# A change to a kernel

A Trainium2 kernel in Tile for eight cores. Each change is traced through the code before it is run; then its result is given, and at the end why.

## The inputs

From the reference program:

~~~python
kernel_name = 'mk_seq_preln_d1_jaxref_r4_b1bb38'
~~~

The reference program's inputs, by name, type and shape, before any split over the cores:

~~~text
L0_attn_q_x: bfloat16 [4, 2048, 256]
L0_attn_ln1_w: bfloat16 [256]
L0_attn_ln1_b: bfloat16 [256]
L0_attn_wq: bfloat16 [256, 256]
L0_attn_bq: bfloat16 [256]
L0_attn_wk: bfloat16 [256, 256]
L0_attn_bk: bfloat16 [256]
L0_attn_wv: bfloat16 [256, 256]
L0_attn_bv: bfloat16 [256]
L0_attn_wo: bfloat16 [256, 256]
L0_attn_bo: bfloat16 [256]
L0_attn_ln2_w: bfloat16 [256]
L0_attn_ln2_b: bfloat16 [256]
L0_attn_fc_w: bfloat16 [256, 1024]
L0_attn_fc_b: bfloat16 [1024]
L0_attn_proj_w: bfloat16 [1024, 256]
L0_attn_proj_b: bfloat16 [256]
L0_ffn_gate_w: bfloat16 [8, 256]
L0_ffn_gate_b: bfloat16 [8]
L0_ffn_expert_w: bfloat16 [8, 256, 256]
L0_ffn_expert_b: bfloat16 [8, 256]
~~~

## The kernel

This version passes the check below.

~~~python
import numpy as np
import concourse.bass as bass
from concourse import mybir
BF = mybir.dt.bfloat16
F32 = mybir.dt.float32
U32 = mybir.dt.uint32
ALU = mybir.AluOpType
ACTF = mybir.ActivationFunctionType
AX = mybir.AxisListType
PE = mybir.EngineType.PE
NB = 4
NR = 8
TOK = 256
EPS = 1e-5
BIG = float(2.0 ** 120)
def input_shard_spec():
    return {"L0_attn_q_x": (None, ("core_a", "core_b", "hbm"), None)}
def _pattern():
    pat = np.zeros((128, 2, 8), np.float32)
    for p in range(128):
        b = p % 32 - 16
        if 0 <= b < 8:
            pat[p, 1, b] = 1.0
            pat[p, 0, :] = -BIG
            pat[p, 0, b] = 0.0
    return pat
def kernel(tc, ins, outs):
    nc = tc.nc
    g = {k.replace("L0_", ""): v for k, v in ins.items()}
    x_d = g["attn_q_x"]
    out_d = outs[0]
    V, S, P, T = nc.vector, nc.scalar, nc.gpsimd, nc.tensor
    ident_d = nc.inline_tensor(np.eye(128, dtype=np.float32), name="ident_c")
    pat_d = nc.inline_tensor(_pattern().reshape(128, 16), name="pat_c")
    fT_dram = [nc.dram_tensor(f"fT_s{b}", [4, 128, TOK], BF) for b in range(NB)]
    v_dram = [nc.dram_tensor(f"v_s{b}", [16, 8, 32, 17], BF) for b in range(NB)]
    a_dram = [nc.dram_tensor(f"a_s{b}", [16, 8, 32, 16], BF) for b in range(NB)]
    with (
        tc.sbuf_pool(name="const", bufs=1) as cp,
        tc.sbuf_pool(name="work", bufs=3) as wp,
        tc.sbuf_pool(name="keep", bufs=1) as kp,
        tc.psum_pool(name="ps", bufs=8) as pp,
    ):
        def psum(dt=F32):
            return pp.tile([128, 512 if dt == F32 else 1024], dt, name="ps", tag="ps")
        Y = nc.sync
        xs = [kp.tile([128, 2, 256], BF, name=f"x{b}") for b in range(NB)]
        def load_x(b):
            Y.dma_start(out=xs[b][:], in_=x_d[b, :, :].rearrange("(p t) d -> p t d", t=2))
        identf = cp.tile([128, 128], F32, name="identf")
        pat32 = cp.tile([128, 2, 8], F32, name="pat32")
        wq_s = cp.tile([128, 2, 3, 256], BF, name="wqkv_raw")
        def col(eng, name, k):
            t = cp.tile([128, k], BF, name=name + "_col")
            eng.dma_start(out=t[:], in_=g[name][:].rearrange("(k p) -> p k", p=128))
            return t
        load_x(0)
        S.dma_start(out=pat32[:], in_=pat_d[:, :].rearrange("p (a b) -> p a b", a=2))
        ln1w = col(P, "attn_ln1_w", 2)
        S.dma_start(out=identf[:], in_=ident_d[:, :])
        S.dma_start(out=wq_s[:, :, 0, :], in_=g["attn_wq"][:, :].rearrange("(k p) n -> p k n", p=128))
        load_x(1)
        S.dma_start(out=wq_s[:, :, 1, :], in_=g["attn_wk"][:, :].rearrange("(k p) n -> p k n", p=128))
        ln1b = col(P, "attn_ln1_b", 2)
        Y.dma_start(out=wq_s[:, :, 2, :], in_=g["attn_wv"][:, :].rearrange("(k p) n -> p k n", p=128))
        load_x(2)
        brow = cp.tile([1, 3, 256], BF, name="brow")
        for i, n in enumerate(("bq", "bk", "bv")):
            Y.dma_start(out=brow[:, i, :], in_=g["attn_" + n][:].unsqueeze(0))
        load_x(3)
        pb_bc = cp.tile([128, 256], BF, name="pb_bc")
        P.dma_start(out=pb_bc[:], in_=g["attn_proj_b"][:].partition_broadcast(128))
        wo = cp.tile([128, 2, 256], BF, name="wo")
        Y.dma_start(out=wo[:], in_=g["attn_wo"][:, :].rearrange("(k p) n -> p k n", p=128))
        bo = cp.tile([128, 256], BF, name="bo")
        V.memset(bo[:], 0.0)
        Y.dma_start(out=bo[0:1, :], in_=g["attn_bo"][:].unsqueeze(0))
        ln2w = col(P, "attn_ln2_w", 2)
        ln2b = col(P, "attn_ln2_b", 2)
        fcb = col(P, "attn_fc_b", 8)
        fc_raw = cp.tile([128, 2, 1024], BF, name="fc_raw")
        Y.dma_start(out=fc_raw[:], in_=g["attn_fc_w"][:, :].rearrange("(k p) n -> p k n", p=128))
        pj = cp.tile([128, 8, 256], BF, name="pj")
        ew = cp.tile([128, 8, 2, 256], BF, name="ew_raw")
        gw = cp.tile([8, 256], BF, name="gw")
        gb = cp.tile([1, 8], BF, name="gb")
        eb = cp.tile([128, 8, 256], BF, name="eb")
        P.memset(eb[:], 0.0)
        def late_loads():
            Y.dma_start(out=pj[:], in_=g["attn_proj_w"][:, :].rearrange("(k p) n -> p k n", p=128))
            Y.dma_start(out=gw[:], in_=g["ffn_gate_w"][:, :])
            Y.dma_start(out=gb[:], in_=g["ffn_gate_b"][:].unsqueeze(0))
            Y.dma_start(out=eb[0:1], in_=g["ffn_expert_b"][:, :].unsqueeze(0))
            Y.dma_start(out=ew[:], in_=g["ffn_expert_w"][:, :, :].rearrange("e (k p) d -> p e k d", p=128))
        ones_row = cp.tile([128, 256], BF, name="ones_row")
        V.memset(ones_row[:], 0.0)
        V.memset(ones_row[0:1, :], 1.0)
        ones32 = cp.tile([1, 128], F32, name="ones32")
        V.memset(ones32[:], 1.0)
        neg1 = cp.tile([128, 1], F32, name="neg1")
        V.memset(neg1[:], -1.0)
        expo = cp.tile([128, 4], F32, name="expo")
        V.memset(expo[:, 0:2], -0.5)
        V.memset(expo[:, 2:4], 0.5)
        pat = cp.tile([128, 2, 8], BF, name="pat")
        V.tensor_copy(out=pat[:], in_=pat32[:])
        ident = cp.tile([128, 128], BF, name="ident")
        V.tensor_copy(out=ident[:], in_=identf[:])
        ln1w32 = cp.tile([128, 2], F32, name="ln1w32")
        V.tensor_copy(out=ln1w32[:], in_=ln1w[:])
        QK = [kp.tile([128, 2, 16, 64], BF, name=f"QK{b}") for b in range(NB)]
        vs = [kp.tile([128, 16, 2, 17], BF, name=f"v{b}") for b in range(NB)]
        def fill_pattern(b, eng):
            for i in range(2):
                eng.tensor_copy(
                    out=QK[b][:, i, :, :].rearrange("p h (n a) -> p h n a", n=8),
                    in_=pat[:, i, :].unsqueeze(1).unsqueeze(3).to_broadcast([128, 16, 8, 8]),
                )
            eng.memset(vs[b][:, :, :, 16:17], 1.0)
        wqkv = cp.tile([128, 2, 3, 256], BF, name="wqkv")
        brow2 = cp.tile([128, 3, 256], BF, name="brow2")
        V.memset(brow2[:], 0.0)
        def scale_w(i):
            for k in range(2):
                if i < 1:
                    V.tensor_scalar(out=wqkv[:, k, i], in0=wq_s[:, k, i], scalar1=ln1w32[:, k : k + 1], scalar2=None, op0=ALU.mult)
                else:
                    S.activation(out=wqkv[:, k, i], in_=wq_s[:, k, i], func=ACTF.Copy, scale=ln1w32[:, k : k + 1])
        def brows():
            for i in range(3):
                ps = psum()
                T.matmul(ps[0:1, 0:256], lhsT=ln1b[:, 0:1], rhs=wq_s[:, 0, i, :], start=True, stop=False)
                T.matmul(ps[0:1, 0:256], lhsT=ln1b[:, 1:2], rhs=wq_s[:, 1, i, :], start=False, stop=True)
                V.scalar_tensor_tensor(
                    out=brow2[0:1, i, :], in0=ps[0:1, 0:256], scalar=1.0 if i < 2 else 0.0, in1=brow[:, i, :],
                    op0=ALU.add, op1=ALU.add)
        fcw = cp.tile([128, 2, 1024], BF, name="fcw")
        fcb2 = cp.tile([128, 8], F32, name="fcb2")
        ewT = cp.tile([128, 2, 8, 256], BF, name="ewT")
        gwT = cp.tile([128, 2, 8], F32, name="gwT")
        gb256 = cp.tile([1, 8], F32, name="gb256")
        ln2w32 = cp.tile([128, 2], F32, name="ln2w32")
        def setup_fc():
            V.tensor_copy(out=ln2w32[:], in_=ln2w[:])
            for k in range(2):
                V.tensor_scalar(out=fcw[:, k], in0=fc_raw[:, k], scalar1=ln2w32[:, k : k + 1], scalar2=None, op0=ALU.mult)
            ps = psum()
            for m in range(8):
                for k in range(2):
                    T.matmul(ps[:, m : m + 1], lhsT=fc_raw[:, k, m * 128 : (m + 1) * 128], rhs=ln2b[:, k : k + 1],
                             start=(k == 0), stop=(k == 1))
            yield
            V.tensor_tensor(out=fcb2[:], in0=ps[:, 0:8], in1=fcb[:], op=ALU.add)
            ps = psum(BF)
            for k in range(2):
                T.transpose(ps[:, k * 8 : (k + 1) * 8], gw[:, k * 128 : (k + 1) * 128], ident[0:8, 0:8])
            yield
            V.tensor_copy(out=gwT[:].rearrange("p k e -> p (k e)"), in_=ps[:, 0:16])
            V.tensor_scalar(out=gb256[:], in0=gb[:], scalar1=float(TOK), scalar2=None, op0=ALU.mult)
        def setup_ew(e2):
            ps = psum(BF)
            pv = ps[:].rearrange("p (e k o) -> p e k o", e=2, k=2)
            for e in range(2):
                for ok in range(2):
                    for dk in range(2):
                        T.transpose(pv[:, e, dk, ok * 128 : (ok + 1) * 128],
                                    ew[:, e2 * 2 + e, ok, dk * 128 : (dk + 1) * 128], ident[:])
                yield
            S.copy(out=ewT[:, :, e2 * 2 : e2 * 2 + 2, :].rearrange("p k e o -> p e k o"), in_=pv)
        def stats(src, tag):
            st = wp.tile([128, 2, 6], F32, name="st", tag=tag + "st")
            mv = wp.tile([128, 2, 2], F32, name="mv", tag=tag + "mv", bufs=4)
            for t in range(2):
                V.bn_stats(out=st[:, t, :], in_=src[:, t, :])
            for t in range(2):
                V.bn_aggr(out=mv[:, t, :], in_=st[:, t, :])
            return mv
        def rstd(mv, tag, two=False):
            n = 2 if two else 1
            u = wp.tile([128, n, 2], F32, name="u", tag=tag + "u")
            r = wp.tile([128, n, 2], F32, name="r", tag=tag, bufs=4)
            if two:
                w = wp.tile([128, 2], F32, name="w", tag=tag + "w")
                V.tensor_scalar(out=u[:, 0, :], in0=mv[:, :, 1], scalar1=1.0 + EPS, scalar2=EPS * EPS, op0=ALU.mult, op1=ALU.add)
                V.tensor_scalar(out=w[:], in0=mv[:, :, 1], scalar1=EPS, scalar2=None, op0=ALU.add)
                V.reciprocal(out=w[:], in_=w[:])
                V.tensor_tensor(out=u[:, 1, :], in0=u[:, 0, :], in1=w[:], op=ALU.mult)
            else:
                V.tensor_scalar(out=u[:, 0, :], in0=mv[:, :, 1], scalar1=EPS, scalar2=None, op0=ALU.add)
            P.tensor_tensor(out=r[:], in0=u[:], in1=expo[:, 0 : 2 * n].rearrange("p (a b) -> p a b", b=2), op=ALU.pow)
            return r
        def apply_ln(src, mv, r, z):
            for t in range(2):
                V.tensor_scalar(out=z[:, t, :], in0=src[:, t, :], scalar1=mv[:, t, 0:1], scalar2=r[:, 0, t : t + 1],
                                op0=ALU.subtract, op1=ALU.mult)
        def transp(zz):
            ps = psum(BF)
            pv = ps[:, 0:512].rearrange("p (k c) -> p k c", k=2)
            for t in range(2):
                for k in range(2):
                    T.transpose(pv[:, k, t * 128 : (t + 1) * 128], zz(t, k), ident[:])
            return pv
        def flat(t):
            return t[:].rearrange("p t n -> p (t n)")
        def batch(b):
            mv = stats(xs[b], "a")
            r12 = rstd(mv, "r12", True)
            yield
            if b == 0:
                scale_w(0)
                scale_w(1)
                scale_w(2)
            yield
            z = wp.tile([128, 2, 256], BF, name="z", tag="z", bufs=4)
            apply_ln(xs[b], mv, r12, z)
            yield
            ps = transp(lambda t, k: z[:, t, k * 128 : (k + 1) * 128])
            if b == 0:
                brows()
            yield
            zT = wp.tile([128, 2, 256], BF, name="zT", tag="zT")
            S.copy(out=zT[:], in_=ps)
            yield
            fT = wp.tile([128, 4, 256], BF, name="fT", tag="fT")
            def qk_mm(i):
                ps = psum()
                for m in range(2):
                    o = ps[:, m * 256 : (m + 1) * 256]
                    for k in range(2):
                        T.matmul(o, lhsT=wqkv[:, k, i, m * 128 : (m + 1) * 128],
                                 rhs=zT[:, k, :].rearrange("p (n j g) -> p j n g", n=8, j=4), start=(k == 0), stop=False)
                    T.matmul(o, lhsT=brow2[:, i, m * 128 : (m + 1) * 128], rhs=ones_row[:, 0:256], start=False, stop=True)
                return ps
            def qk_exp(ps):
                e = wp.tile([128, 512], BF, name="e", tag="e")
                S.activation(out=e[:], in_=ps[:], func=ACTF.Exp, bias=neg1[:])
                return e
            def qk_elu(i, e, ps):
                V.scalar_tensor_tensor(out=fT[:, 2 * i : 2 * i + 2, :].rearrange("p m c -> p (m c)"), in0=e[:], scalar=1.0,
                                       in1=ps[:], op0=ALU.min, op1=ALU.max)
            q_ps = qk_mm(0)
            yield
            e0 = qk_exp(q_ps)
            k_ps = qk_mm(1)
            yield
            qk_elu(0, e0, q_ps)
            e1 = qk_exp(k_ps)
            v_ps = psum()
            for t in range(2):
                o = v_ps[:, t * 256 : (t + 1) * 256]
                for k in range(2):
                    T.matmul(o, lhsT=zT[:, k, t * 128 : (t + 1) * 128], rhs=wqkv[:, k, 2, :], start=(k == 0), stop=False)
                T.matmul(o, lhsT=ones_row[:, 0:128], rhs=brow2[:, 2, :], start=False, stop=True)
            yield
            qk_elu(1, e1, k_ps)
            S.copy(out=vs[b][:, :, :, 0:16].rearrange("p h t e -> p t h e"),
                   in_=v_ps[:].rearrange("p (t h e) -> p t h e", t=2, h=16))
            yield
            Y.dma_start(out=fT_dram[b][:, :, :].rearrange("i p c -> p i c"), in_=fT[:])
            Y.dma_start(out=v_dram[b][:].rearrange("h (t n) s e -> (n s) (h t) e", t=2),
                        in_=vs[b][:].rearrange("p h t e -> p (h t) e"))
            for _ in range(DMA_W):
                yield
            for j in range(4):
                Y.dma_start(
                    out=QK[b][32 * j : 32 * j + 16].rearrange("d i h c -> d (i h) c"),
                    in_=fT_dram[b][:, :, j * 64 : (j + 1) * 64].rearrange("i (h d) c -> d (i h) c", d=16))
            Vg = wp.tile([128, 32, 17], BF, name="Vg", tag="Vg")
            Y.dma_start(out=Vg[:], in_=v_dram[b][:].rearrange("h n s e -> (h n) s e"))
            yield
            xr = kp.tile([128, 2, 256], BF, name=f"xr{b}")
            P.tensor_tensor(out=xr[:], in0=xs[b][:], in1=pb_bc[:].unsqueeze(1).to_broadcast([128, 2, 256]), op=ALU.add)
            for _ in range(DMA_W):
                yield
            A = wp.tile([128, 32, 16], BF, name="A", tag="A")
            sps, sms, ops = {}, {}, {}
            def stage1(js, i):
                for j in js:
                    sps[j * 2 + i] = psum()
                for gg in range(4):
                    c0 = i * 4 + gg
                    for j in js:
                        T.matmul(sps[j * 2 + i][:, gg * 128 : (gg + 1) * 128],
                                 lhsT=QK[b][32 * j : 32 * j + 24, 1].rearrange("p h (n a) -> p (h n) a", a=8)[:, :, c0],
                                 rhs=QK[b][32 * j : 32 * j + 24, 0].rearrange("p h (n a) -> p (h n) a", a=8)[:, :, c0], start=True, stop=True,
                                 tile_position=(32 * j, 0))
            def mask(js, i):
                for j in js:
                    u = j * 2 + i
                    sm = sms[u] = wp.tile([128, 512], BF, name="sm", tag="sm", bufs=8)
                    if u in (2, 3, 6):
                        V.tensor_scalar(out=sm[:], in0=sps[u][:], scalar1=0.0, scalar2=None, op0=ALU.max)
                    else:
                        S.activation(out=sm[:], in_=sps[u][:], func=ACTF.Relu)
            def stage2(js, i):
                for j in js:
                    u = j * 2 + i
                    if u // 4 not in ops:
                        ops[u // 4] = psum()
                    for gg in range(4):
                        gi = u * 4 + gg
                        T.matmul(ops[u // 4][:, (gi % 16) * 17 : (gi % 16) * 17 + 17],
                                 lhsT=sms[u][:, gg * 128 : (gg + 1) * 128], rhs=Vg[:, gi, :], start=True, stop=True)
            def norm(hf):
                ov = ops[hf][:, 0 : 16 * 17].rearrange("p (g e) -> p g e", e=17)
                dn = wp.tile([128, 16, 1], F32, name="dn", tag="dn")
                V.tensor_scalar(out=dn[:], in0=ov[:, :, 16:17], scalar1=1e-6, scalar2=None, op0=ALU.add)
                V.reciprocal(out=dn[:], in_=dn[:])
                V.tensor_tensor(out=A[:, hf * 16 : (hf + 1) * 16, :], in0=ov[:, :, 0:16],
                                in1=dn[:].to_broadcast([128, 16, 16]), op=ALU.mult)
            parts = [((0, 1), 0), ((0, 1), 1), ((2, 3), 0), ((2, 3), 1)]
            for i in range(7):
                if i < 4:
                    stage1(*parts[i])
                if 1 <= i < 5:
                    mask(*parts[i - 1])
                if 2 <= i < 6:
                    stage2(*parts[i - 2])
                if i == 4:
                    norm(0)
                if i == 6:
                    norm(1)
                yield
            Y.dma_start(out=a_dram[b][:].rearrange("h n s e -> (h n) s e"), in_=A[:])
            for _ in range(DMA_W):
                yield
            at = wp.tile([128, 2, 256], BF, name="at", tag="at")
            for t in range(2):
                Y.dma_start(out=at[:, t, :].rearrange("p (h e) -> p h e", h=16),
                            in_=a_dram[b][:, 4 * t : 4 * t + 4].rearrange("h n s e -> (n s) h e"))
            for _ in range(DMA_W):
                yield
            ps = transp(lambda t, k: at[:, t, k * 128 : (k + 1) * 128])
            yield
            tT = wp.tile([128, 2, 256], BF, name="tT", tag="tT")
            S.copy(out=tT[:], in_=ps)
            yield
            ps = psum()
            for t in range(2):
                o = ps[:, t * 256 : (t + 1) * 256]
                for k in range(2):
                    T.matmul(o, lhsT=tT[:, k, t * 128 : (t + 1) * 128], rhs=wo[:, k, :], start=(k == 0), stop=False)
                T.matmul(o, lhsT=ones_row[:, 0:128], rhs=bo[:], start=False, stop=True)
            yield
            xp = wp.tile([128, 2, 256], BF, name="xp", tag="xp")
            for t in range(2):
                V.scalar_tensor_tensor(out=xp[:, t, :], in0=z[:, t, :], scalar=r12[:, 1, t : t + 1],
                                       in1=ps[:, t * 256 : (t + 1) * 256], op0=ALU.mult, op1=ALU.add)
            mv = stats(xp, "b")
            r = rstd(mv, "r3")
            xs_ = wp.tile([128, 2, 256], BF, name="xs_", tag="xs_")
            P.tensor_tensor(out=xs_[:], in0=xp[:], in1=xr[:], op=ALU.add)
            yield
            yield
            hz = wp.tile([128, 2, 256], BF, name="hz", tag="hz")
            apply_ln(xp, mv, r, hz)
            yield
            ps = transp(lambda t, k: hz[:, t, k * 128 : (k + 1) * 128])
            yield
            hT = wp.tile([128, 2, 256], BF, name="hT", tag="hT")
            S.copy(out=hT[:], in_=ps)
            yield
            gl = wp.tile([128, 8, 256], BF, name="gl", tag="gl")
            fps = {}
            for m2 in range(5):
                if m2 < 4:
                    ps = fps[m2] = psum()
                    for mm in range(2):
                        m = m2 * 2 + mm
                        for k in range(2):
                            T.matmul(ps[:, mm * 256 : (mm + 1) * 256], lhsT=fcw[:, k, m * 128 : (m + 1) * 128], rhs=hT[:, k, :],
                                     start=(k == 0), stop=(k == 1))
                if m2 >= 1:
                    for mm in range(2):
                        m = m2 * 2 - 2 + mm
                        S.activation(out=gl[:, m, :], in_=fps[m2 - 1][:, mm * 256 : (mm + 1) * 256], func=ACTF.Gelu,
                                     bias=fcb2[:, m : m + 1])
                yield
            ps = psum()
            for t in range(2):
                for m in range(8):
                    T.matmul(ps[:, t * 256 : (t + 1) * 256], lhsT=gl[:, m, t * 128 : (t + 1) * 128], rhs=pj[:, m, :],
                             start=(m == 0), stop=(m == 7))
                yield
            x1 = kp.tile([128, 2, 256], BF, name=f"x1_{b}")
            V.tensor_tensor(out=flat(x1), in0=ps[:], in1=flat(xs_), op=ALU.add)
            mv = stats(x1, "c")
            r = rstd(mv, "r4")
            yield
            yield
            y = wp.tile([128, 2, 256], BF, name="y", tag="y")
            apply_ln(x1, mv, r, y)
            yield
            ps = transp(lambda t, k: y[:, t, k * 128 : (k + 1) * 128])
            yield
            ys = wp.tile([128, 2], F32, name="ys", tag="ys")
            yT = wp.tile([128, 2, 256], BF, name="yT", tag="yT", bufs=4)
            for k in range(2):
                S.activation(out=yT[:, k, :], in_=ps[:, k, :], func=ACTF.Copy, accum_out=ys[:, k : k + 1])
            yield
            ps = psum()
            for k in range(2):
                T.matmul(ps[0:1, 0:8], lhsT=ys[:, k : k + 1], rhs=gwT[:, k, :], start=(k == 0), stop=(k == 1))
            yield
            mine = wp.tile([1, 8], F32, name="mine", tag="mine")
            V.tensor_tensor(out=mine[:], in0=ps[0:1, 0:8], in1=gb256[:], op=ALU.add)
            send_gate(b, mine)
            for _ in range(GATE_W):
                yield
            ps = psum()
            T.matmul(ps[:, 0:64], lhsT=ones32[:], rhs=every[b][:].rearrange("p r e -> p (r e)"), start=True, stop=True)
            yield
            L = wp.tile([128, 8], F32, name="L", tag="L")
            V.tensor_reduce(out=L[:], in_=ps[:, 0:64].rearrange("p (r e) -> p e r", r=8), axis=AX.X, op=ALU.add)
            m8 = wp.tile([128, 8], F32, name="m8", tag="m8")
            V.max(out=m8[:], in_=L[:])
            ix = wp.tile([128, 8], U32, name="ix", tag="ix")
            V.max_index(out=ix[:], in_max=m8[:], in_values=L[:])
            d = wp.tile([128, 1], F32, name="d", tag="d")
            V.tensor_tensor(out=d[:], in0=m8[:, 0:1], in1=m8[:, 1:2], op=ALU.subtract)
            yield
            er = [nc.values_load(ix[0:1, r : r + 1], engines=[PE], min_val=0, max_val=7) for r in range(2)]
            th = wp.tile([128, 1], F32, name="th", tag="th")
            S.activation(out=th[:], in_=d[:], func=ACTF.Tanh, scale=0.5 / 2048.0)
            yield
            gt = wp.tile([128, 2], F32, name="gt", tag="gt")
            V.tensor_scalar(out=gt[:, 0:1], in0=th[:], scalar1=0.5, scalar2=0.5, op0=ALU.mult, op1=ALU.add)
            V.tensor_scalar(out=gt[:, 1:2], in0=th[:], scalar1=-0.5, scalar2=0.5, op0=ALU.mult, op1=ALU.add)
            gps = {}
            acc = x1
            for r in range(3):
                if r < 2:
                    ps = gps[r] = psum()
                    for t in range(2):
                        o = ps[:, t * 256 : (t + 1) * 256]
                        for k in range(2):
                            T.matmul(o, lhsT=yT[:, k, t * 128 : (t + 1) * 128],
                                     rhs=ewT[:, k, bass.ds(er[r], 1), :].rearrange("p e o -> p (e o)"),
                                     start=(k == 0), stop=False)
                        T.matmul(o, lhsT=ones_row[:, 0:128], rhs=eb[:, bass.ds(er[r], 1), :].rearrange("p e o -> p (e o)"),
                                 start=False, stop=True)
                if r >= 1:
                    G = wp.tile([128, 2, 256], BF, name="G", tag="G")
                    S.activation(out=flat(G), in_=gps[r - 1][:], func=ACTF.Gelu)
                    nx = wp.tile([128, 2, 256], BF, name="nx", tag=f"nx{r}")
                    V.scalar_tensor_tensor(out=flat(nx), in0=flat(G), scalar=gt[:, r - 1 : r], in1=flat(acc),
                                           op0=ALU.mult, op1=ALU.add)
                    acc = nx
                yield
            send_out(b, acc)
        def setup():
            yield from setup_fc()
            for e2 in range(4):
                yield from setup_ew(e2)
        DMA_W, GATE_W, LAG = 5, 6, 10
        every = [kp.tile([1, 8, 8], F32, name=f"ev{b}") for b in range(NB)]
        recv = [kp.tile([128, 8, 512], BF, name=f"rc{b}") for b in range(NB)]
        extra = {1: [lambda: fill_pattern(0, V)], 5: [lambda: fill_pattern(1, P)], 15: [lambda: fill_pattern(2, P)],
                 25: [lambda: fill_pattern(3, P)], 12: [late_loads]}
        ET = mybir.EngineType
        with (
            tc.collective(replica_groups=[list(range(8))], shared_outs=[e[:] for e in every] + [e[:] for e in recv], sems=8) as cc,
            tc.manual_schedule(engines={ET.PE, ET.Activation, ET.DVE, ET.Pool, ET.SP}),
        ):
            def send_gate(b, mine):
                n = cc.remote_dma_broadcast_einops(every[b][:], mine[:], remote_sem=cc.sems[b], repeat="R p e -> S p R e")
                cc.wait_inc(cc.sems[b], n, acquire=[every[b][:]])
            def send_out(b, acc):
                n = cc.remote_dma_broadcast_einops(recv[b][:], flat(acc), remote_sem=cc.sems[4 + b],
                                                   repeat="R p f -> S p R f")
                cc.wait_inc(cc.sems[4 + b], n, acquire=[recv[b][:]])
                Y.dma_start(out=out_d[b, :, :].rearrange("(r p t) d -> p r (t d)", r=8, p=128), in_=recv[b][:])
            work = [(LAG * b, batch(b)) for b in range(NB)] + [(24, setup())]
            slot = 0
            while work:
                for start, gen in list(work):
                    if slot >= start and next(gen, 0) == 0:
                        work.remove((start, gen))
                for f in extra.get(slot, ()):
                    f()
                slot += 1
~~~

## The check

Each version is built for the chip and then run in the instruction-level simulator with its race detector on. The run must end, and the outputs must be finite and agree with the reference within bounds. A version can fail by a data race, a semaphore race, a deadlock, NaN or inf, wrong values, a read of memory that it has not written, or a refusal by the build. The simulator fills memory that was never written with NaN and refuses most reads of bytes that still belong to an earlier tile. Tile gives a tile its slot at its first write; tiles of one tag take their slots in the order in which the code first writes them, while other ready work may be reordered; a deadlock over slots is found when the kernel is built. The race detector takes semaphore waits and drains, with what follows from them, as order. Queue order serves between TensorE's matmuls and transposes, except in the row-tile case below; on another engine it does not order a compute instruction's write after an earlier compute instruction's read, whatever the distance. It also counts as data races, when nothing orders them, two engines on one PSUM bank and 32-partition quadrant, reads included; two matmuls from different row tiles of one tiling mode into one bank and quadrant; and two Pool instructions in which different Q7 cores both read or both write the same 16 partitions, the cores being counted from each operand's start partition. A wait on an engine's compute instruction covers its earlier compute instructions. Most reads of SBUF or PSUM bytes last written under another tensor's name are refused, padding included.

## Change 1, to the kernel above

~~~diff
--- before.py
+++ after.py
@@ -452,7 +452,7 @@
             yield from setup_fc()
             for e2 in range(4):
                 yield from setup_ew(e2)
-        DMA_W, GATE_W, LAG = 5, 6, 10
+        DMA_W, GATE_W, LAG = 5, 6, 7
         every = [kp.tile([1, 8, 8], F32, name=f"ev{b}") for b in range(NB)]
         recv = [kp.tile([128, 8, 512], BF, name=f"rc{b}") for b in range(NB)]
         extra = {1: [lambda: fill_pattern(0, V)], 5: [lambda: fill_pattern(1, P)], 15: [lambda: fill_pattern(2, P)],
~~~

### Trace

1. The diff has one hunk. `DMA_W, GATE_W, LAG = 5, 6, 10` becomes `5, 6, 7`. `LAG` is used only in `work = [(LAG * b, batch(b)) ...]`. Batches start at slots 0, 7, 14, 21 instead of 0, 10, 20, 30. `setup()` stays at 24, and the `extra` slots stay at 1, 5, 12, 15, 25. No shape, index, tag or semaphore number changes; the interleaving does.

2. Relative slots of `batch`, counted by yields: stats 0, z 2, transpose 3, zT 4, q 5, k 6, v 7, last elu and vs copy 8, stores 9, QK/Vg loads 14, xr 15, attention 20 to 26, A store 27, `at` 32, transpose 37, wo 39, xp 40, hz 42, fc 45 to 49, proj 50 to 51, x1 52, y 54, yT 56, gate 57, `send_gate` 58, gate read 64, `er` 66, experts 67 to 69, `send_out` 70.

3. Do the fixed `extra` fills still precede their users? `fill_pattern(b)` must be issued before the vs store (9) and the QK load (14), which overwrites rows of the pattern.
 - Batch 1: fill 5, store 16, load 21.
 - Batch 2: fill 15, store 23, load 28.
 - Batch 3: fill 25, store 30, load 35.
 The batch 3 margin is 5 slots, still positive, so no unwritten ones column or clobbered row appears.

4. Do setup results precede their readers? `late_loads` at 12 writes gw and ew, which setup reads from 25 and 26. Setup ends at slot 34. `fcw` is first read at slot 45, `gwT` at 57, `ewT` at 67. Batch 0 does not move, and later batches come after it.

5. Can a three-buffer tag block? Batch 3's first write is now 21 slots behind batch 0's instead of 30, so a lifetime over 21 slots could deadlock. The long ones are z (2 to 40), r12 and mv (0 to 40), with `bufs=4`, one per batch. Of the others, xs_ lives 40 to 52, Vg 14 to 25, gl 46 to 51, A 24 to 27, at 32 to 37. The e tag takes two per batch over slots 6 to 8, less than the 7-slot spacing. sm takes eight over 21 to 25, and the next batch starts at 28. None reaches 21.

6. Can `ps`, with 8 banks, run out? The densest region is batch 1's attention (27 to 33), batch 3's QKV (slots 26 to 29) and setup.
 - Slot 28 enters with two sps, batch 3's q and k, and one ew tile: 5. `stage1` adds two: 7. `mask` releases two: 5. Batch 3 reads q before v is written: still 5.
 - Slot 29 enters with two sps, k, v and ew: 5; then 7, mask 5, ops 6; batch 3 frees two.
 - Slot 30: 3 plus ew, plus 2, is 6.
 Earlier, slot 21 (batch 0 attention, batch 2 q and k) peaks at 6, and slot 22 at 6. Slot 37 gives 1 + 3 + 2 = 6; slot 44 gives 6. The early brows tiles at slot 3 are alone.

7. Would strict rotation change that? The k bank of batch 3 is first written at 27. Before its last read at 29 come two sps, v, an ew tile, two sps and one ops: seven. The eighth following tile would need its bank, so it holds. For q the count is six; for the ew tile of slot 26, six.

8. Do new PSUM neighbours conflict? `stage1` uses row tiles with `tile_position=(32 * j, 0)`, each j into its own `sps` tile. A reused bank is written only after the mask read of its previous tile, a cross-engine wait that itself follows the matmul. The Trainium skill warns that different row tiles may not share a bank at once; the slot release keeps them apart.

9. Collectives: `every[b]`, `recv[b]`, `sems[b]` and `sems[4 + b]` are per batch, each waited on once after its own send. All cores emit one order, so no wait precedes a send it needs. PE registers `er` live 66 to 68, less than 7 slots.

10. DRAM buffers are per batch too, so closer batches never share bytes; each store precedes its loads by 5 slots in the same generator, unchanged.

11. The riskiest place is PSUM at slots 28 and 29, seven of eight banks live; `bufs=8` with the masks and `qk_elu(0, e0, q_ps)` before v closes it. No fault was found, so the forecast is a pass.

Verdict before the run: it passes the check (chance of passing: 93 in 100).

### Result

The version passed the check.

## Why change 1 passed

A near version read memory that it had not written, or went out of bounds:

~~~text
concourse.bass_interp.WorkerFailure: Worker process crashed during simulation: 1 (exit code 1), 2 (exit code 1), 3 (exit code 1), 4 (exit code 1), 5 (exit code 1), 6 (exit code 1), 7 (exit code 1), 8 (exit code 1)
Worker 1 raised RuntimeError: Attempt to read data for sbuf tensor v2_173 (id: 41) accessed memory that's partially uninitialized
(The other workers' errors are in this exception's `raised`, and on stderr.)
~~~

From that version to this one:

~~~diff
--- before.py
+++ after.py
@@ -453,5 +453,5 @@
             for e2 in range(4):
                 yield from setup_ew(e2)
-        DMA_W, GATE_W, LAG = 5, 6, 3
+        DMA_W, GATE_W, LAG = 5, 6, 7
         every = [kp.tile([1, 8, 8], F32, name=f"ev{b}") for b in range(NB)]
         recv = [kp.tile([128, 8, 512], BF, name=f"rc{b}") for b in range(NB)]
~~~

The place nearest to breaking is the fixed schedule of `fill_pattern` in `extra`, because `LAG` moves the batches and not the fills. A batch stores `vs[b]` to DRAM in its relative slot 9, all 17 columns. `S.copy` writes columns 0 to 15; `eng.memset(vs[b][:, :, :, 16:17], 1.0)` alone writes column 16. Within a slot the generators run before the `extra` functions.

With `LAG` 3, batch 2 starts at slot 6 and stores at 15, the slot of its fill, so the store is traced first. Column 16 is then unwritten, which fits "v2_173 ... partially uninitialized": `v2` is `vs[2]`. Batch 3 would store at 18 and fill at 25 (not run that far).

With `LAG` 7 the stores fall at 16, 23 and 30, after fills at 5, 15 and 25. The QK loads fall at 21, 28 and 35, also later, so the pattern does not overwrite loaded rows. `15: [lambda: fill_pattern(2, P)]` against `LAG * b` keeps it right.

The rule comes from the code and the message: the fill of column 16 must be traced before the store that reads it.

On a chip. No chip run of this version is shown, and a pass in the simulator leaves that open.

The trace in hindsight. Step 3 decided it, and its slots recount correctly; step 11 ranks PSUM as riskiest, though the near version broke on the fill. Three false details.

Step 5, "r12 and mv (0 to 40)": the `mv` of `stats(xs[b], "a")` is last read by `apply_ln` at slot 2; only `r12` reaches 40.

Step 6, "The early brows tiles at slot 3 are alone": batch 0's transpose tile shares that slot, making four tiles.

Step 9, "each waited on once": `cc.wait_inc` executes nothing here; later accesses to the acquired buffers wait, such as the `every[b]` matmul and the `recv[b]` store.

The bank counts of steps 6 and 7 recount (peak seven). The pass settles, for the simulator, the slot and bank doubts.

To carry over. When a change alters the spacing of software-pipelined batches, recompute each batch's first read against work pinned to absolute slots, including which runs first within a slot.
